# A change to a kernel

A Trainium2 kernel in Tile for eight cores. Each change is traced through the code before it is run; then its result is given, and at the end why.

## The inputs

From the reference program:

~~~python
kernel_name = 'mk_seq_preln_d1_jaxref_r8_ea5418'
~~~

The reference program's inputs, by name, type and shape, before any split over the cores:

~~~text
L0_attn_x: bfloat16 [2, 1024, 256]
L0_attn_W_K: bfloat16 [16, 128, 256]
L0_attn_W_Q: bfloat16 [16, 128, 256]
L0_attn_W_V: bfloat16 [16, 128, 256]
L0_attn_W_O: bfloat16 [256, 2048]
L0_ffn_router_weight: bfloat16 [32, 256]
L0_ffn_e_score_correction_bias: bfloat16 [32]
L0_ffn_gate_proj: bfloat16 [32, 128, 256]
L0_ffn_up_proj: bfloat16 [32, 128, 256]
L0_ffn_down_proj: bfloat16 [32, 256, 128]
L0_ffn_shared_gate: bfloat16 [256, 256]
L0_ffn_shared_up: bfloat16 [256, 256]
L0_ffn_shared_down: bfloat16 [256, 256]
~~~

## The kernel

This version passes the check below.

~~~python
import concourse.bass as bass
from concourse import mybir
from concourse.masks import make_identity
from contextlib import ExitStack
BF = mybir.dt.bfloat16
F32 = mybir.dt.float32
FH = mybir.dt.float16
ALU = mybir.AluOpType
ACTF = mybir.ActivationFunctionType
AX = mybir.AxisListType
ENG = mybir.EngineType
RG = [list(range(8))]
SCALE = 128 ** -0.5
SHIFT = -3.0
def input_shard_spec():
    return {}
def kernel(tc, ins, outs):
    nc = tc.nc
    x = ins["L0_attn_x"].rearrange("b t d -> (b t) d")
    out = outs[0].rearrange("b t d -> (b t) d")
    wq = ins["L0_attn_W_Q"].rearrange("h i d -> (h i) d")
    wk = ins["L0_attn_W_K"].rearrange("h i d -> (h i) d")
    wv = ins["L0_attn_W_V"].rearrange("h i d -> (h i) d")
    wo = ins["L0_attn_W_O"]
    rw = ins["L0_ffn_router_weight"]
    rb = ins["L0_ffn_e_score_correction_bias"]
    wg = ins["L0_ffn_gate_proj"].rearrange("e i d -> (e i) d")
    wu = ins["L0_ffn_up_proj"].rearrange("e i d -> (e i) d")
    wd = ins["L0_ffn_down_proj"].rearrange("e h i -> (e h) i")
    sg, su, sd = ins["L0_ffn_shared_gate"], ins["L0_ffn_shared_up"], ins["L0_ffn_shared_down"]
    V, A, G, PE = nc.vector, nc.scalar, nc.gpsimd, nc.tensor
    pid = nc.sync.partition_id()
    with ExitStack() as ctx:
        cp = ctx.enter_context(tc.sbuf_pool(name="cp", bufs=1))
        w2 = ctx.enter_context(tc.sbuf_pool(name="w2", bufs=2))
        hp = ctx.enter_context(tc.sbuf_pool(name="hp", bufs=4))
        dr = ctx.enter_context(tc.tile_pool(name="dr", bufs=1, space=bass.MemoryType.DRAM))
        pS = ctx.enter_context(tc.psum_pool(name="pS", bufs=3))
        pZ = ctx.enter_context(tc.psum_pool(name="pZ", bufs=3))
        pM = ctx.enter_context(tc.psum_pool(name="pM", bufs=2))
        ctx.enter_context(tc.manual_schedule(engines={ENG.PE, ENG.Activation, ENG.DVE, ENG.Pool, ENG.SP}))
        xs = []
        for c in range(4):
            t = cp.tile([128, 4, 256], BF, name=f"x{c}")
            A.dma_start(out=t[:], in_=x[c * 512:(c + 1) * 512, :].rearrange("(j p) d -> p j d", p=128))
            xs.append(t)
        def loadT(name, src, rows, cols):
            t = cp.tile([128, cols // 128, rows], BF, name=name)
            nc.sync.dma_start_transpose(out=t[:], in_=src)
            return t
        wqT = loadT("wqT", wq[bass.ds(pid * 256, 256), :], 256, 256)
        wkT = loadT("wkT", wk[bass.ds(pid * 256, 256), :], 256, 256)
        wvT = loadT("wvT", wv[bass.ds(pid * 256, 256), :], 256, 256)
        woT = loadT("woT", wo[:, bass.ds(pid * 256, 256)], 256, 256)
        mine = cp.tile([128, 3072], BF, name="mine")
        nc.sync.dma_start_transpose(out=mine[:, 0:1024].rearrange("p (a r) -> p a r", a=2), in_=wg[bass.ds(pid * 512, 512), :])
        nc.sync.dma_start_transpose(out=mine[:, 1024:2048].rearrange("p (a r) -> p a r", a=2), in_=wu[bass.ds(pid * 512, 512), :])
        nc.sync.dma_start_transpose(out=mine[:, 2048:3072].rearrange("p (a r) -> p a r", a=1), in_=wd[bass.ds(pid * 1024, 1024), :])
        xo = cp.tile([128, 2, 256], BF, name="xo")
        xv = x.rearrange("(T cc rp) d -> cc rp T d", T=2, cc=2)
        for cc in range(2):
            nc.sync.dma_start(out=xo[cc * 64:(cc + 1) * 64, :, :], in_=xv[cc][bass.ds(pid * 64, 64), :, :])
        bias = cp.tile([128, 32], BF, name="bias")
        nc.sync.dma_start(out=bias[:], in_=rb.rearrange("(o e) -> o e", o=1).broadcast_to([128, 32]))
        shn = []
        for nm, src in (("sgn", sg), ("sun", su), ("sdn", sd)):
            t = cp.tile([128, 2, 256], BF, name=nm)
            A.dma_start(out=t[:], in_=src.rearrange("(a p) d -> p a d", p=128))
            shn.append(t)
        rwn = cp.tile([32, 256], BF, name="rwn")
        A.dma_start(out=rwn[:], in_=rw[:, :])
        identh = cp.tile([128, 128], FH, name="identh")
        make_identity(nc, identh[:])
        mhalf = cp.tile([128, 4], F32, name="mhalf")
        G.memset(mhalf[:], -0.5)
        shift = cp.tile([128, 1], F32, name="shift")
        G.memset(shift[:], SHIFT)
        ident = cp.tile([128, 128], BF, name="ident")
        make_identity(nc, ident[:])
        vx = []
        for c in range(4):
            t = cp.tile([128, 4, 2, 129], FH, name=f"vx{c}")
            G.memset(t[:, :, :, 128:129], 1.0)
            vx.append(t)
        identf = cp.tile([128, 128], F32, name="identf")
        tri = cp.tile([128, 8, 8], F32, name="tri")
        rwf = cp.tile([128, 2, 32], F32, name="rwf")
        biasf = cp.tile([128, 32], F32, name="biasf")
        rall = cp.tile([128, 32], F32, name="rall")
        def late_consts():
            make_identity(nc, identf[:])
            G.memset(tri[:], 1.0)
            G.affine_select(out=tri[:], in_=tri[:], compare_op=ALU.is_gt, fill=0.0, base=0,
                            pattern=[[1, 8], [-1, 8]], channel_multiplier=0)
            G.tensor_copy(biasf[:], bias[:])
        xT = [cp.tile([128, 2, 512], FH, name=f"xT{c}") for c in range(4)]
        qT = [cp.tile([128, 2, 512], FH, name=f"qT{c}") for c in range(4)]
        kT = [cp.tile([128, 2, 512], FH, name=f"kT{c}") for c in range(4)]
        lnst = {}
        def ln_stats(c):
            st = w2.tile([128, 4, 6], F32, name="st")
            mv = w2.tile([128, 4, 2], F32, name="mv")
            ve = w2.tile([128, 4], F32, name="ve")
            rs = w2.tile([128, 4], F32, name="rs")
            for j in range(4):
                V.bn_stats(out=st[:, j, :], in_=xs[c][:, j, :])
            for j in range(4):
                V.bn_aggr(out=mv[:, j, :], in_=st[:, j, :])
            V.tensor_scalar_add(ve[:], mv[:, :, 1], 1e-5)
            G.tensor_tensor(out=rs[:], in0=ve[:], in1=mhalf[:], op=ALU.pow)
            lnst[c] = (mv, rs)
        def ln_apply(c):
            mv, rs = lnst[c]
            xn = w2.tile([128, 4, 256], FH, name="xn")
            for j in range(4):
                V.tensor_scalar(out=xn[:, j, :], in0=xs[c][:, j, :], scalar1=mv[:, j, 0:1], scalar2=rs[:, j:j + 1],
                                op0=ALU.subtract, op1=ALU.mult)
            p = pM.tile([128, 2, 512], FH, name="m")
            for j in range(4):
                for kb in range(2):
                    PE.transpose(p[:, kb, j * 128:(j + 1) * 128], xn[:, j, kb * 128:(kb + 1) * 128], identh[:])
            V.tensor_copy(xT[c][:], p[:])
        def qkv_unit(c, u):
            p = pS.tile([128, 512], F32, name="S")
            if u < 4:
                w, dst = ((wqT, qT), (wkT, kT))[u // 2]
                h = u % 2
                for kb in range(2):
                    PE.matmul(p[:], lhsT=w[:, kb, h * 128:(h + 1) * 128], rhs=xT[c][:, kb, :], start=kb == 0, stop=kb == 1)
                A.copy(dst[c][:, h, :], p[:])
            else:
                for jj in range(2):
                    j = (u - 4) * 2 + jj
                    for kb in range(2):
                        PE.matmul(p[:, jj * 256:(jj + 1) * 256], lhsT=xT[c][:, kb, j * 128:(j + 1) * 128], rhs=wvT[:, kb, :],
                                  start=kb == 0, stop=kb == 1)
                V.tensor_copy(vx[c][:, (u - 4) * 2:(u - 3) * 2, :, 0:128], p[:].rearrange("p (j h e) -> p j h e", j=2, h=2))
        shT = []
        def shared_T(i):
            p = pM.tile([128, 2, 256], BF, name="m")
            for a in range(2):
                for kb in range(2):
                    PE.transpose(p[:, kb, a * 128:(a + 1) * 128], shn[i][:, a, kb * 128:(kb + 1) * 128], ident[:])
            t = cp.tile([128, 2, 256], BF, name=f"shT{i}")
            A.copy(t[:], p[:])
            shT.append(t)
        def router_T():
            p = pM.tile([128, 2, 32], BF, name="m")
            for kb in range(2):
                PE.transpose(p[:, kb, :], rwn[:, kb * 128:(kb + 1) * 128], ident[0:32, 0:32])
            A.copy(rwf[:], p[:])
        def s_step(c, h, u):
            s = pS.tile([128, 512], F32, name="S")
            e = hp.tile([128, 512], FH, name="P")
            P = []
            off = 0
            if u < 0:
                kbs = [(c - 1, u + 4)]
            else:
                kbs = [(c, 0)] if u == 0 else [(c, 1)] if u == 1 else [(c, 2), (c, 3)]
            for kc, kb in kbs:
                q0 = kb if kc == c else 0
                n = 512 - q0 * 128
                PE.matmul(s[:, off:off + n], lhsT=kT[kc][:, h, kb * 128:(kb + 1) * 128], rhs=qT[c][:, h, q0 * 128:],
                          start=True, stop=True)
                P.append((e, off, kc, kb, q0))
                off += n
            A.activation(out=e[:, 0:off], in_=s[:, 0:off], func=ACTF.Exp, scale=SCALE, bias=shift[:])
            if u == 2:
                dv = e[:, 0:512].rearrange("p (a b) -> p a b", a=2)[:, :, 0:128]
                G.affine_select(out=dv, in_=dv, compare_op=ALU.is_ge, fill=0.0, base=0,
                                pattern=[[0, 2], [1, 128]], channel_multiplier=-1)
            elif u >= 0:
                dv = e[:, 0:128]
                G.affine_select(out=dv, in_=dv, compare_op=ALU.is_ge, fill=0.0, base=0,
                                pattern=[[1, 128]], channel_multiplier=-1)
            return P
        zst = {}
        def av_step(c, h, P):
            for e, off, kc, kb, q0 in P:
                for qt in range(q0, 4):
                    b = qt // 2
                    first = (c, h, b) not in zst
                    if first:
                        zst[(c, h, b)] = pZ.tile([128, 2, 129], F32, name="z")
                    z = zst[(c, h, b)]
                    PE.matmul(z[:, qt % 2, :], lhsT=e[:, off + (qt - q0) * 128:off + (qt - q0 + 1) * 128],
                              rhs=vx[kc][:, kb, h, :], start=first, stop=(kc == c and kb == qt), skip_group_check=True)
        zsb = {}
        def z_evac(c, h, b):
            z = zst.pop((c, h, b))
            i = (c * 2 + h) * 4 + b * 2
            r = rall[:, i:i + 2].unsqueeze(2)
            V.reciprocal(r, z[:, :, 128:129])
            zs = w2.tile([128, 2, 128], FH, name=f"zs{b}")
            V.tensor_tensor(out=zs[:], in0=z[:, :, 0:128], in1=r.to_broadcast([128, 2, 128]), op=ALU.mult)
            zsb[(c, h, b)] = zs
        zTs = {}
        def z_tr(c, h):
            p = pM.tile([128, 512], FH, name="m")
            for qt in range(4):
                PE.transpose(p[:, qt * 128:(qt + 1) * 128], zsb[(c, h, qt // 2)][:, qt % 2, :], identh[:])
            zT = w2.tile([128, 512], FH, name=f"zT{h}")
            V.tensor_copy(zT[:], p[:])
            zTs[(c, h)] = zT
        parts = [cp.tile([128, 4, 256], FH, name=f"part{c}") for c in range(4)]
        def oproj(c, hf):
            p = pS.tile([128, 512], F32, name="S")
            for q in range(2):
                qt = hf * 2 + q
                for h in range(2):
                    PE.matmul(p[:, q * 256:(q + 1) * 256], lhsT=zTs[(c, h)][:].rearrange("p (a f) -> p f a", f=4)[:, qt, :],
                              rhs=woT[:, h, :], start=h == 0, stop=h == 1)
            V.tensor_copy(parts[c][:, hf * 2:hf * 2 + 2, :].rearrange("p a b -> p (a b)"), p[:])
        res = [cp.tile([128, 256], FH, name=f"res{T}") for T in range(2)]
        def reduce_chunk(c):
            part = parts[c]
            dst = res[c // 2][(c % 2) * 64:(c % 2) * 64 + 64, :]
            with tc.collective(replica_groups=RG, shared_outs=[dst], shared_ins=[part[:]], sems=1, stream=f"r{c}") as cc_:
                (recv,) = cc_.sems
                inc = cc_.remote_dma_broadcast_einops(dst, part[:], remote_sem=recv, reduce="R (S t) j d -> S (t j) d",
                                                      op=ALU.add)
                cc_.wait_inc(recv, inc, acquire=[dst], acquire_for_writing=[part[:]])
        info = [{}, {}]
        def route_a(T):
            x1 = cp.tile([128, 256], F32, name=f"x1_{T}")
            V.tensor_tensor(out=x1[:], in0=res[T][:], in1=xo[:, T, :], op=ALU.add)
            st = w2.tile([128, 6], F32, name="st2")
            mv = w2.tile([128, 2], F32, name="mv2")
            ve = w2.tile([128, 1], F32, name="ve2")
            rs = w2.tile([128, 1], F32, name="rs2")
            V.bn_stats(out=st[:], in_=x1[:])
            V.bn_aggr(out=mv[:], in_=st[:])
            V.tensor_scalar_add(ve[:], mv[:, 1:2], 1e-5)
            G.tensor_tensor(out=rs[:], in0=ve[:], in1=mhalf[:, 0:1], op=ALU.pow)
            xn = w2.tile([128, 256], F32, name="xn2")
            V.tensor_scalar(out=xn[:], in0=x1[:], scalar1=mv[:, 0:1], scalar2=rs[:], op0=ALU.subtract, op1=ALU.mult)
            info[T].update(x1=x1, xn=xn)
        def route_b(T):
            xn = info[T]["xn"]
            p = pM.tile([128, 2, 128], F32, name="m")
            for kb in range(2):
                PE.transpose(p[:, kb, :], xn[:, kb * 128:(kb + 1) * 128], identf[:])
            xnf = w2.tile([128, 2, 128], F32, name="xnf")
            xnb = cp.tile([128, 2, 128], BF, name=f"xnb{T}")
            V.tensor_copy(xnf[:], p[:])
            V.tensor_copy(xnb[:], p[:])
            info[T].update(xnf=xnf, xnb=xnb)
        def route_c(T):
            xnf = info[T]["xnf"]
            lg = pM.tile([128, 32], F32, name="m")
            for kb in range(2):
                PE.matmul(lg[:], lhsT=xnf[:, kb, :], rhs=rwf[:, kb, :], start=kb == 0, stop=kb == 1)
            en = w2.tile([128, 32], F32, name="en")
            A.activation(out=en[:], in_=lg[:], func=ACTF.Exp, scale=-1.0)
            info[T].update(en=en)
        def route_d(T):
            en = info[T]["en"]
            den = w2.tile([128, 32], F32, name="den")
            V.tensor_scalar_add(den[:], en[:], 1.0)
            sc = w2.tile([128, 32], F32, name="sc")
            V.reciprocal(sc[:], den[:])
            sb = w2.tile([128, 32], F32, name="sb")
            V.tensor_tensor(out=sb[:], in0=sc[:], in1=biasf[:], op=ALU.add)
            s4 = sb[:].rearrange("p (g a b) -> p g a b", g=8, a=2)
            mx = w2.tile([128, 8, 2], F32, name="mx")
            sm = w2.tile([128, 8, 2], F32, name="sm")
            V.tensor_tensor(out=mx[:], in0=s4[:, :, :, 0], in1=s4[:, :, :, 1], op=ALU.max)
            V.tensor_tensor(out=sm[:], in0=s4[:, :, :, 0], in1=s4[:, :, :, 1], op=ALU.add)
            g1 = w2.tile([128, 8], F32, name="g1")
            g2 = w2.tile([128, 8], F32, name="g2")
            gs = w2.tile([128, 8], F32, name="gs")
            V.tensor_tensor(out=g1[:], in0=mx[:, :, 0], in1=mx[:, :, 1], op=ALU.add)
            V.tensor_tensor(out=g2[:], in0=sm[:, :, 0], in1=sm[:, :, 1], op=ALU.max)
            V.tensor_tensor(out=gs[:], in0=g1[:], in1=g2[:], op=ALU.max)
            ga = w2.tile([128, 8, 8], F32, name="ga")
            gb = w2.tile([128, 8, 8], F32, name="gb")
            gi = gs[:].unsqueeze(2).to_broadcast([128, 8, 8])
            gj = gs[:].unsqueeze(1).to_broadcast([128, 8, 8])
            V.tensor_tensor(out=ga[:], in0=gj, in1=gi, op=ALU.is_gt)
            V.tensor_tensor(out=gb[:], in0=gj, in1=gi, op=ALU.is_equal)
            V.tensor_tensor(out=gb[:], in0=gb[:], in1=tri[:], op=ALU.mult)
            V.tensor_tensor(out=ga[:], in0=ga[:], in1=gb[:], op=ALU.add)
            rk = w2.tile([128, 8], F32, name="rk")
            V.tensor_reduce(out=rk[:], in_=ga[:], axis=AX.X, op=ALU.add)
            gm = w2.tile([128, 8], F32, name="gm")
            V.tensor_scalar(out=gm[:], in0=rk[:], scalar1=3.5, scalar2=None, op0=ALU.is_lt)
            ms = w2.tile([128, 8, 4], F32, name="ms")
            V.tensor_tensor(out=ms[:], in0=sb[:].rearrange("p (g e) -> p g e", g=8),
                            in1=gm[:].unsqueeze(2).to_broadcast([128, 8, 4]), op=ALU.mult)
            msf = ms[:].rearrange("p g e -> p (g e)")
            V.tensor_scalar_add(msf, msf, 0.0)
            m8 = w2.tile([128, 8], F32, name="m8")
            V.max(out=m8[:], in_=msf)
            mr = w2.tile([128, 32], F32, name="mr")
            V.match_replace(out=mr[:], in_to_replace=m8[:], in_values=msf, imm_value=-3e38)
            w = w2.tile([128, 32], F32, name="w")
            V.tensor_scalar(out=w[:], in0=mr[:], scalar1=-2e38, scalar2=None, op0=ALU.is_lt)
            V.tensor_tensor(out=w[:], in0=w[:], in1=sc[:], op=ALU.mult)
            ws = w2.tile([128, 1], F32, name="ws")
            V.tensor_reduce(out=ws[:], in_=w[:], axis=AX.X, op=ALU.add)
            V.tensor_scalar_add(ws[:], ws[:], 1e-20)
            V.reciprocal(ws[:], ws[:])
            cb = w2.tile([128, 32], BF, name="cb")
            V.tensor_scalar(out=cb[:], in0=w[:], scalar1=ws[:], scalar2=2.5, op0=ALU.mult, op1=ALU.mult)
            info[T].update(cb=cb)
        def route_e(T):
            pt = pM.tile([32, 128], BF, name="m")
            PE.transpose(pt[:], info[T]["cb"][:], ident[:])
            ct = w2.tile([32, 128], BF, name="ct")
            V.tensor_copy(ct[:], pt[:])
            cd = dr.tile([1, 4096], BF, name=f"cd{T}")
            nc.sync.dma_start(out=cd[:].rearrange("o (e t) -> (o e) t", e=32), in_=ct[:])
            cB = cp.tile([128, 32, 128], BF, name=f"cB{T}")
            nc.sync.dma_start(out=cB[:].rearrange("p e t -> p (e t)"), in_=cd[:].broadcast_to([128, 4096]))
            info[T].update(cB=cB)
        ylive = {}
        def gu_step(T, R):
            ne = 2 if R is None else 4
            n = ne * 128
            xnb = info[T]["xnb"]
            g = pS.tile([128, 512], F32, name="S")
            u = pZ.tile([128, 512], F32, name="z")
            for dst, si, base in ((g, 0, 0), (u, 1, 1024)):
                for e in range(ne):
                    for kb in range(2):
                        lw = shT[si][:, kb, e * 128:(e + 1) * 128] if R is None else \
                            gall[:, R, base + kb * 512 + e * 128:base + kb * 512 + (e + 1) * 128]
                        PE.matmul(dst[:, e * 128:(e + 1) * 128], lhsT=lw, rhs=xnb[:, kb, :], start=kb == 0, stop=kb == 1)
            s = hp.tile([128, 512], BF, name="s")
            A.activation(out=s[:, 0:n], in_=g[:, 0:n], func=ACTF.Silu)
            hh = hp.tile([128, 512], BF, name="hh")
            V.tensor_tensor(out=hh[:, 0:n], in0=s[:, 0:n], in1=u[:, 0:n], op=ALU.mult)
            if R is not None:
                hc = hp.tile([128, 512], BF, name="hc")
                V.tensor_tensor(out=hc[:], in0=hh[:], in1=info[T]["cB"][:, R * 4:(R + 1) * 4, :].rearrange("p e t -> p (e t)"), op=ALU.mult)
                hh = hc
            return hh
        def down_step(T, R, hh, first, last):
            ne = 2 if R is None else 4
            if first:
                ylive[T] = pZ.tile([128, 256], F32, name="z")
            y = ylive[T]
            for e in range(ne):
                rhs = shT[2][:, e, :] if R is None else gall[:, R, 2048 + e * 256:2048 + (e + 1) * 256]
                PE.matmul(y[:], lhsT=hh[:, e * 128:(e + 1) * 128], rhs=rhs, start=first and e == 0, stop=last and e == ne - 1)
        def finish(T):
            o = w2.tile([128, 256], BF, name="o")
            V.tensor_tensor(out=o[:], in0=ylive[T][:], in1=info[T]["x1"][:], op=ALU.add)
            oall = cp.tile([128, 8, 256], BF, name=f"oall{T}")
            with tc.collective(replica_groups=RG, shared_outs=[oall[:]], sems=1, stream=f"o{T}") as cc_:
                (recv,) = cc_.sems
                inc = cc_.remote_dma_broadcast_einops(oall[:], o[:], remote_sem=recv, repeat="R p f -> S p R f")
                cc_.wait_inc(recv, inc, acquire=[oall[:]])
            ov = out.rearrange("(T cc R p) d -> T cc p R d", T=2, cc=2, R=8)
            for cc in range(2):
                eng = nc.sync if cc == 0 else A
                eng.dma_start(out=ov[T, cc], in_=oall[cc * 64:(cc + 1) * 64, :, :])
        ln_stats(0)
        ln_apply(0)
        ln_stats(1)
        ln_apply(1)
        for u in (0, 2, 1, 3, 4, 5):
            qkv_unit(0, u)
        for i in range(3):
            shared_T(i)
        router_T()
        gall = cp.tile([128, 8, 3072], BF, name="gall")
        with tc.collective(replica_groups=RG, shared_outs=[gall[:]], sems=1, stream="w") as cc_:
            (recv,) = cc_.sems
            inc = cc_.remote_dma_broadcast_einops(gall[:], mine[:], remote_sem=recv, repeat="R p f -> S p R f")
            cc_.wait_inc(recv, inc, acquire=[gall[:]])
        late_consts()
        steps = []
        for c in range(4):
            for h in range(2):
                for u in ([-4, -3, -2, -1] if c % 2 else []) + [0, 1, 2]:
                    steps.append((c, h, u))
        first_of = {c: min(i for i, s in enumerate(steps) if s[0] == c) for c in range(4)}
        due = {}
        def at(i, fn):
            due.setdefault(i, []).append(fn)
        order = (0, 2, 1, 3, 4, 5)
        for n, u in enumerate(order):
            at(n, lambda u=u: qkv_unit(1, u))
        at(first_of[1] + 0, lambda: ln_stats(2))
        at(first_of[1] + 2, lambda: ln_apply(2))
        for n, u in enumerate(order):
            at(first_of[1] + 4 + n, lambda u=u: qkv_unit(2, u))
        at(first_of[1] + 8, lambda: ln_stats(3))
        at(first_of[1] + 11, lambda: ln_apply(3))
        for n, u in enumerate(order):
            at(first_of[2] + n, lambda u=u: qkv_unit(3, u))
        f3 = first_of[3]
        at(f3 + 2, lambda: route_a(0))
        at(f3 + 4, lambda: route_b(0))
        at(f3 + 5, lambda: route_c(0))
        at(f3 + 6, lambda: route_d(0))
        at(f3 + 8, lambda: route_e(0))
        for c in range(4):
            for h in range(2):
                last = max(i for i, s in enumerate(steps) if s[:2] == (c, h))
                at(last + 1, lambda c=c, h=h: z_evac(c, h, 0))
                at(last + 2, lambda c=c, h=h: z_evac(c, h, 1))
                fin = c == 3 and h == 1
                at(last + (3 if fin else 4), lambda c=c, h=h: z_tr(c, h))
                if h == 1:
                    at(last + (4 if fin else 5), lambda c=c: oproj(c, 0))
                    at(last + (4 if fin else 6), lambda c=c: oproj(c, 1))
                    at(last + (5 if fin else 8), lambda c=c: reduce_chunk(c))
        n = len(steps)
        ffn = []
        for T in range(2):
            for R in [None] + list(range(8)):
                ffn.append((T, R))
        LOOK = 2
        Ps, hhs = {}, {}
        total = n + 2
        i = 0
        nf = len(ffn)
        f0 = n - 0
        at(f0 + 6, lambda: route_a(1))
        at(f0 + 7, lambda: route_b(1))
        at(f0 + 7, lambda: route_c(1))
        at(f0 + 8, lambda: route_d(1))
        at(f0 + 8, lambda: route_e(1))
        for i in range(max(n + 2, f0 + nf + LOOK)):
            if i < n:
                Ps[i] = s_step(*steps[i])
            j = i - f0
            if 0 <= j < nf:
                hhs[j] = gu_step(*ffn[j])
            if 0 <= i - 2 < n:
                c, h, u = steps[i - 2]
                av_step(c, h, Ps.pop(i - 2))
            if 0 <= j - LOOK < nf:
                T, R = ffn[j - LOOK]
                down_step(T, R, hhs.pop(j - LOOK), R is None, R == 7)
                if R == 7:
                    finish(T)
            for fn in due.pop(i, []):
                fn()
        assert not due, due
~~~

## The check

Each version is built for the chip and then run in the instruction-level simulator with its race detector on. The run must end, and the outputs must be finite and agree with the reference within bounds. A version can fail by a data race, a semaphore race, a deadlock, NaN or inf, wrong values, a read of memory that it has not written, or a refusal by the build. The simulator fills memory that was never written with NaN and refuses most reads of bytes that still belong to an earlier tile. Tile gives a tile its slot at its first write; tiles of one tag take their slots in the order in which the code first writes them, while other ready work may be reordered; a deadlock over slots is found when the kernel is built. The race detector takes semaphore waits and drains, with what follows from them, as order. Queue order serves between TensorE's matmuls and transposes, except in the row-tile case below; on another engine it does not order a compute instruction's write after an earlier compute instruction's read, whatever the distance. It also counts as data races, when nothing orders them, two engines on one PSUM bank and 32-partition quadrant, reads included; two matmuls from different row tiles of one tiling mode into one bank and quadrant; and two Pool instructions in which different Q7 cores both read or both write the same 16 partitions, the cores being counted from each operand's start partition. A wait on an engine's compute instruction covers its earlier compute instructions. Most reads of SBUF or PSUM bytes last written under another tensor's name are refused, padding included.

## Change 1, to the kernel above

~~~diff
--- before.py
+++ after.py
@@ -34,24 +34,27 @@
         cp = ctx.enter_context(tc.sbuf_pool(name="cp", bufs=1))
         w2 = ctx.enter_context(tc.sbuf_pool(name="w2", bufs=2))
         hp = ctx.enter_context(tc.sbuf_pool(name="hp", bufs=4))
+        hq = ctx.enter_context(tc.sbuf_pool(name="hq", bufs=8))
         dr = ctx.enter_context(tc.tile_pool(name="dr", bufs=1, space=bass.MemoryType.DRAM))
         pS = ctx.enter_context(tc.psum_pool(name="pS", bufs=3))
         pZ = ctx.enter_context(tc.psum_pool(name="pZ", bufs=3))
         pM = ctx.enter_context(tc.psum_pool(name="pM", bufs=2))
         ctx.enter_context(tc.manual_schedule(engines={ENG.PE, ENG.Activation, ENG.DVE, ENG.Pool, ENG.SP}))
-        xs = []
-        for c in range(4):
-            t = cp.tile([128, 4, 256], BF, name=f"x{c}")
-            A.dma_start(out=t[:], in_=x[c * 512:(c + 1) * 512, :].rearrange("(j p) d -> p j d", p=128))
-            xs.append(t)
+        xs = [cp.tile([128, 4, 256], BF, name=f"x{c}") for c in range(4)]
+        def load_x(eng, c):
+            eng.dma_start(out=xs[c][:], in_=x[c * 512:(c + 1) * 512, :].rearrange("(j p) d -> p j d", p=128))
         def loadT(name, src, rows, cols):
             t = cp.tile([128, cols // 128, rows], BF, name=name)
             nc.sync.dma_start_transpose(out=t[:], in_=src)
             return t
+        load_x(A, 0)
+        load_x(A, 1)
         wqT = loadT("wqT", wq[bass.ds(pid * 256, 256), :], 256, 256)
         wkT = loadT("wkT", wk[bass.ds(pid * 256, 256), :], 256, 256)
         wvT = loadT("wvT", wv[bass.ds(pid * 256, 256), :], 256, 256)
+        load_x(nc.sync, 2)
         woT = loadT("woT", wo[:, bass.ds(pid * 256, 256)], 256, 256)
+        load_x(nc.sync, 3)
         mine = cp.tile([128, 3072], BF, name="mine")
         nc.sync.dma_start_transpose(out=mine[:, 0:1024].rearrange("p (a r) -> p a r", a=2), in_=wg[bass.ds(pid * 512, 512), :])
         nc.sync.dma_start_transpose(out=mine[:, 1024:2048].rearrange("p (a r) -> p a r", a=2), in_=wu[bass.ds(pid * 512, 512), :])
@@ -255,6 +258,9 @@
             A.activation(out=en[:], in_=lg[:], func=ACTF.Exp, scale=-1.0)
             info[T].update(en=en)
         def route_d(T):
+            for _ in route_parts(T):
+                pass
+        def route_parts(T):
             en = info[T]["en"]
             den = w2.tile([128, 32], F32, name="den")
             V.tensor_scalar_add(den[:], en[:], 1.0)
@@ -267,12 +273,14 @@
             sm = w2.tile([128, 8, 2], F32, name="sm")
             V.tensor_tensor(out=mx[:], in0=s4[:, :, :, 0], in1=s4[:, :, :, 1], op=ALU.max)
             V.tensor_tensor(out=sm[:], in0=s4[:, :, :, 0], in1=s4[:, :, :, 1], op=ALU.add)
+            yield
             g1 = w2.tile([128, 8], F32, name="g1")
             g2 = w2.tile([128, 8], F32, name="g2")
             gs = w2.tile([128, 8], F32, name="gs")
             V.tensor_tensor(out=g1[:], in0=mx[:, :, 0], in1=mx[:, :, 1], op=ALU.add)
             V.tensor_tensor(out=g2[:], in0=sm[:, :, 0], in1=sm[:, :, 1], op=ALU.max)
             V.tensor_tensor(out=gs[:], in0=g1[:], in1=g2[:], op=ALU.max)
+            yield
             ga = w2.tile([128, 8, 8], F32, name="ga")
             gb = w2.tile([128, 8, 8], F32, name="gb")
             gi = gs[:].unsqueeze(2).to_broadcast([128, 8, 8])
@@ -281,6 +289,7 @@
             V.tensor_tensor(out=gb[:], in0=gj, in1=gi, op=ALU.is_equal)
             V.tensor_tensor(out=gb[:], in0=gb[:], in1=tri[:], op=ALU.mult)
             V.tensor_tensor(out=ga[:], in0=ga[:], in1=gb[:], op=ALU.add)
+            yield
             rk = w2.tile([128, 8], F32, name="rk")
             V.tensor_reduce(out=rk[:], in_=ga[:], axis=AX.X, op=ALU.add)
             gm = w2.tile([128, 8], F32, name="gm")
@@ -290,6 +299,7 @@
                             in1=gm[:].unsqueeze(2).to_broadcast([128, 8, 4]), op=ALU.mult)
             msf = ms[:].rearrange("p g e -> p (g e)")
             V.tensor_scalar_add(msf, msf, 0.0)
+            yield
             m8 = w2.tile([128, 8], F32, name="m8")
             V.max(out=m8[:], in_=msf)
             mr = w2.tile([128, 32], F32, name="mr")
@@ -297,6 +307,7 @@
             w = w2.tile([128, 32], F32, name="w")
             V.tensor_scalar(out=w[:], in0=mr[:], scalar1=-2e38, scalar2=None, op0=ALU.is_lt)
             V.tensor_tensor(out=w[:], in0=w[:], in1=sc[:], op=ALU.mult)
+            yield
             ws = w2.tile([128, 1], F32, name="ws")
             V.tensor_reduce(out=ws[:], in_=w[:], axis=AX.X, op=ALU.add)
             V.tensor_scalar_add(ws[:], ws[:], 1e-20)
@@ -329,13 +340,15 @@
                         PE.matmul(dst[:, e * 128:(e + 1) * 128], lhsT=lw, rhs=xnb[:, kb, :], start=kb == 0, stop=kb == 1)
             s = hp.tile([128, 512], BF, name="s")
             A.activation(out=s[:, 0:n], in_=g[:, 0:n], func=ACTF.Silu)
-            hh = hp.tile([128, 512], BF, name="hh")
+            hh = hq.tile([128, 512], BF, name="hh")
             V.tensor_tensor(out=hh[:, 0:n], in0=s[:, 0:n], in1=u[:, 0:n], op=ALU.mult)
-            if R is not None:
-                hc = hp.tile([128, 512], BF, name="hc")
-                V.tensor_tensor(out=hc[:], in0=hh[:], in1=info[T]["cB"][:, R * 4:(R + 1) * 4, :].rearrange("p e t -> p (e t)"), op=ALU.mult)
-                hh = hc
             return hh
+        def c_step(T, R, hh):
+            if R is None:
+                return hh
+            hc = hp.tile([128, 512], BF, name="hc")
+            V.tensor_tensor(out=hc[:], in0=hh[:], in1=info[T]["cB"][:, R * 4:(R + 1) * 4, :].rearrange("p e t -> p (e t)"), op=ALU.mult)
+            return hc
         def down_step(T, R, hh, first, last):
             ne = 2 if R is None else 4
             if first:
@@ -357,14 +370,11 @@
                 eng = nc.sync if cc == 0 else A
                 eng.dma_start(out=ov[T, cc], in_=oall[cc * 64:(cc + 1) * 64, :, :])
         ln_stats(0)
+        ln_stats(1)
         ln_apply(0)
-        ln_stats(1)
-        ln_apply(1)
         for u in (0, 2, 1, 3, 4, 5):
             qkv_unit(0, u)
-        for i in range(3):
-            shared_T(i)
-        router_T()
+        ln_apply(1)
         gall = cp.tile([128, 8, 3072], BF, name="gall")
         with tc.collective(replica_groups=RG, shared_outs=[gall[:]], sems=1, stream="w") as cc_:
             (recv,) = cc_.sems
@@ -392,11 +402,19 @@
         for n, u in enumerate(order):
             at(first_of[2] + n, lambda u=u: qkv_unit(3, u))
         f3 = first_of[3]
-        at(f3 + 2, lambda: route_a(0))
-        at(f3 + 4, lambda: route_b(0))
-        at(f3 + 5, lambda: route_c(0))
-        at(f3 + 6, lambda: route_d(0))
-        at(f3 + 8, lambda: route_e(0))
+        for i in range(3):
+            at(first_of[1] + 1 + i, lambda i=i: shared_T(i))
+        at(first_of[1] + 5, router_T)
+        at(f3 + 3, lambda: route_a(0))
+        at(f3 + 5, lambda: route_b(0))
+        at(f3 + 7, lambda: route_c(0))
+        def part(T):
+            if "gen" not in info[T]:
+                info[T]["gen"] = route_parts(T)
+            next(info[T]["gen"], None)
+        for k in range(6):
+            at(f3 + 8 + k, lambda: part(0))
+        at(f3 + 14, lambda: route_e(0))
         for c in range(4):
             for h in range(2):
                 last = max(i for i, s in enumerate(steps) if s[:2] == (c, h))
@@ -413,18 +431,17 @@
         for T in range(2):
             for R in [None] + list(range(8)):
                 ffn.append((T, R))
-        LOOK = 2
         Ps, hhs = {}, {}
-        total = n + 2
-        i = 0
         nf = len(ffn)
-        f0 = n - 0
+        f0 = n
         at(f0 + 6, lambda: route_a(1))
         at(f0 + 7, lambda: route_b(1))
         at(f0 + 7, lambda: route_c(1))
-        at(f0 + 8, lambda: route_d(1))
-        at(f0 + 8, lambda: route_e(1))
-        for i in range(max(n + 2, f0 + nf + LOOK)):
+        for k in range(6):
+            at(f0 + 8 + k // 3, lambda: part(1))
+        at(f0 + 9, lambda: route_e(1))
+        LOOK = [2, 6]
+        for i in range(f0 + nf + LOOK[1]):
             if i < n:
                 Ps[i] = s_step(*steps[i])
             j = i - f0
@@ -433,11 +450,13 @@
             if 0 <= i - 2 < n:
                 c, h, u = steps[i - 2]
                 av_step(c, h, Ps.pop(i - 2))
-            if 0 <= j - LOOK < nf:
-                T, R = ffn[j - LOOK]
-                down_step(T, R, hhs.pop(j - LOOK), R is None, R == 7)
-                if R == 7:
-                    finish(T)
+            for T in range(2):
+                jj = j - LOOK[T]
+                if T * 9 <= jj < T * 9 + 9:
+                    R = ffn[jj][1]
+                    down_step(T, R, c_step(T, R, hhs.pop(jj)), R is None, R == 7)
+                    if R == 7:
+                        finish(T)
             for fn in due.pop(i, []):
                 fn()
         assert not due, due
~~~

### Trace

1. The hunks, in order.
- Pools: a new SBUF pool `hq`, bufs=8.
- Loads: `xs` is created as a list. x0 and x1 load on ACT. x2 loads on SP before `woT`, x3 on SP after it.
- Router: `route_d`'s body becomes the generator `route_parts` with five `yield`s.
- FFN: tag `hh` moves from `hp` (4 slots) to `hq` (8). The `hc` multiply moves into `c_step`.
- Prologue: `ln_stats(1)` precedes `ln_apply(0)`; `ln_apply(1)` follows `qkv_unit(0, ·)`. `shared_T` and `router_T` leave the prologue.
- Schedule: those transposes and the route(0) stages get new step numbers.
- Main loop: `LOOK` becomes `[2, 6]`, with a per-T down step and a new range.

2. Step numbers. Chunks 0 and 2 have 2×3 steps, chunks 1 and 3 have 2×7. So n = 40, `first_of` = 0, 6, 20, 26, and f3 = 26.

3. Loads. Each `xs[c]` is a separate tile in `cp`, filled whole by one DMA under its own name. `ln_stats(2)` runs at step 6 and `ln_stats(3)` at 14, both emitted after the loads, so Tile inserts the wait on each DMA. Do plain copies between SP transposes matter? The Trainium skill's DMA page forbids two transposing streams in flight from different queues and says that a transpose next to ordinary DMAs needs nothing. All transposes stay on SP. This closes.

4. LayerNorm slots. Tags `mv` and `rs` in `w2` have two slots. Can `ln_stats(1)` before `ln_apply(0)` overwrite chunk 0's statistics? Chunk 0 takes one slot and chunk 1 the other. The third user, `ln_stats(2)`, comes at step 6, after `ln_apply(0)` and `ln_apply(1)` were emitted. `ln_stats(3)` at 14 follows `ln_apply(2)` at 8, and `ln_apply(3)` is at 17. At most two pairs are live.

5. Who writes `xT[1]` before it is read? `ln_apply(1)` is still in the prologue, and `qkv_unit(1, ·)` runs in the dues of steps 0 to 5. The first score that reads `qT[1]` is step 6. `qkv_unit(0, ·)` reads only `xT[0]`. Closed.

6. Moved transposes. `shared_T(0..2)` run at 7, 8, 9 and `router_T` at 11. They append to `shT` in order 0, 1, 2 because `i=i` is bound. The first reader of `shT` is `gu_step(0, None)` at step 40; `rwf` is read in `route_c(0)` at 33. Sources `shn` and `rwn` are ACT loads from the start. Their PSUM tiles use `pM` tag `m`, two slots, each copied out in the same call, so no slot is held across a later allocation. At step 8 `ln_apply(2)` and `shared_T(1)` share the tag, one after the other, each closed by its own copy.

7. Route for T=0. `reduce_chunk(0)` is at 5+8 = 13 and `reduce_chunk(1)` at 19+8 = 27. `route_a(0)` at 29 reads both halves of `res[0]` after that. `route_b` is at 31, `route_c` at 33, the parts at 34 to 39, `route_e` at 40. Five yields make six segments, and six `next(..., None)` calls are scheduled. The sixth reaches `info[T].update(cb=cb)` and returns the default. `en` is fetched at the first `next`, when `route_c` has stored it. The lambdas use no `k`.

8. Can tiles held across yields lose their slots? `sc` lives from part 1 to part 5, `ms` from part 4 to 5, `w` from 5 to 6. Their tags occur only in `route_parts`, and T=1 starts at 48, taking second slots. `xn2`, `xnf` and `en` likewise have one tile per T. Interleaved z and LayerNorm tiles carry other tags.

9. Route for T=1. For c=3, h=1, last = 39: `z_tr` at 42, `oproj` at 43, `reduce_chunk(3)` at 44; `reduce_chunk(2)` is at 33. `route_a(1)` is at 46, b and c at 47. `8 + k // 3` gives three parts at 48 and three at 49. `route_e(1)` is also at 49, registered after the parts, and dues run in registration order, so `cb` exists. `gu_step` j=9 is at step 49, before that step's dues, and needs only `xnb` from 47.

10. FFN loop. T=0: jj 0 to 8 come at j = 2 to 10, steps 42 to 50. The first `c_step` with R=0 is at 43, after `route_e(0)` at 40 made `cB`. T=1: jj 9 to 17 come at j = 15 to 23, steps 55 to 63. R=0 is at 56, after 49. The range is 40+18+6 = 64, so step 63 runs, and `finish(1)` with it. Every `hhs[jj]` was stored six steps before its pop. For R=None, `hh` has 256 columns written and `down_step` reads e = 0, 1, the same 256.

11. Slots of `hh`: is 8 enough for a lag of 6? At step 49 the allocation of hh9 meets hh7 and hh8 live. At 55 hh9 to hh15 are live, seven tiles; hh9 is then read by the down step. At 56 hh10 to hh16 are live, again seven. hh16 and hh17 reuse slots whose last readers were emitted earlier, so each release precedes the claim in program order. With the old four slots this would have been a cycle; with eight it is not. Tag `hc` is written and then read in the same step.

12. PSUM tag `z`, three slots. At 40, z(3,1,0) and z(3,1,1) are live and `u` takes the third. Step 39 (u=2) touches only qt 2 and 3, so evacuating b=0 at 40 follows its last matmul; b=1 is evacuated at 41. At 42 `u` is followed by `y` for T=0, which lives until `finish(0)` at 50. `y` for T=1 starts at 55, while `u` ends at 57. Each `u` is consumed inside `gu_step` by the `hh` multiply, leaving at most `y` and two `u`s. `y` has a bank of its own, so `start` at its first matmul clears no neighbouring group.

13. Could DVE order make a cycle across engines? DVE may block at 46 in `route_a(1)` on the remote reduction, and PE may then stall on a `u` slot. The reduction's inputs come from `oproj` at 43, emitted earlier on every engine, and the collectives keep the order w, r0 to r3, o0, o1 on all cores. No wait points forward in the code.

14. DVE operands. `c_step` multiplies two bf16 SBUF tiles, both from partition 0, so the quadrant warning on two SBUF inputs does not apply. Reuse of an `hh` slot after a PE or DVE read gets Tile's semaphore, as it is a tile release.

15. SBUF. `hq` adds 8 KiB and `hp` loses 4. The rough total: `cp` about 144 KiB (gall 48, x/q/k 24, cB 16), `w2` about 18, `hp` 12, `hq` 8; about 182 KiB against the Trainium skill's SBUF figure of roughly 208 usable. Staging inside the collective helper is not printed, but 26 KiB is left.

16. Weighing. No fault was found. The riskiest new access is the delayed read of `hh` for T=1, six steps after its write; it closes on `hq` with `bufs=8` against seven live tiles. Next is the split router, which closes on six `next` calls for five yields, with `route_e` registered last. The forecast is that the version passes, with the unprinted collective internals as the remaining doubt.

Verdict before the run: it passes the check (chance of passing: 89 in 100).

### Result

The version passed the check.

## Why change 1 passed

A near version read memory that it had not written, or went out of bounds:

~~~text
concourse.bass_interp.WorkerFailure: Worker process crashed during simulation: 1 (exit code 1), 6 (exit code 1)
Worker 1 raised RuntimeError: Attempt to read data for sbuf tensor res0_197 (id: 50) accessed memory that's partially uninitialized
(The other workers' errors are in this exception's `raised`, and on stderr.)
~~~

From that version to this one:

~~~diff
--- before.py
+++ after.py
@@ -406,7 +406,7 @@
             at(first_of[1] + 1 + i, lambda i=i: shared_T(i))
         at(first_of[1] + 5, router_T)
-        at(f3 + 1, lambda: route_a(0))
-        at(f3 + 4, lambda: route_b(0))
-        at(f3 + 6, lambda: route_c(0))
+        at(f3 + 3, lambda: route_a(0))
+        at(f3 + 5, lambda: route_b(0))
+        at(f3 + 7, lambda: route_c(0))
         def part(T):
             if "gen" not in info[T]:
@@ -414,5 +414,5 @@
             next(info[T]["gen"], None)
         for k in range(6):
-            at(f3 + 7 + k, lambda: part(0))
+            at(f3 + 8 + k, lambda: part(0))
         at(f3 + 14, lambda: route_e(0))
         for c in range(4):
~~~

The change moves `route_a(0)`, whose `V.tensor_tensor(out=x1[:], in0=res[T][:], ...)` reads all 128 partitions of `res[0]`. `reduce_chunk(0)` fills the first 64 and `reduce_chunk(1)` the other 64. The second call is due at 19 + 8 = 27. Here `at(f3 + 3, lambda: route_a(0))` gives 26 + 3 = 29, so the read is emitted after it.

The near version had `f3 + 1` = 27, the same step. `due` runs its functions in registration order, and the route lines are registered before the loop that registers `reduce_chunk`. There `route_a(0)` was emitted first, with partitions 64 to 127 never written. That fits the message: `res0_197` is "partially uninitialized". The message names the tensor but no instruction; in the printed code the `x1` addition is the only read of `res`.

The deciding rule comes from the tools' settled behaviour: `cc_.wait_inc(..., acquire=[dst], ...)` makes this core's later reads and writes of `dst` wait and executes nothing itself. A read emitted earlier does not wait for that reduction.

The kernel before the change had `f3 + 2` = 28, also past 27. `route_a(1)` at 46 follows `reduce_chunk(3)` at 44.

The trace in hindsight. Step 7 decided it: `reduce_chunk(1)` at 27, `route_a(0)` at 29, "reads both halves of `res[0]` after that". Step 9 does the same for T=1, 44 before 46.

Step 10 is false in "Every `hhs[jj]` was stored six steps before its pop": with `LOOK = [2, 6]` the lag is two steps for T=0 and six for T=1. Its conclusion stands.

Step 16 named the delayed `hh` read as riskiest. The near run failed on `res0`, which step 7 had already closed. Steps 15 and 16 left the collective helper's internals open; the pass settles that for the simulator, not for a chip (not run).

To carry over. When a change renumbers steps in a table of due functions, compare each reader's step with the step of every collective that fills part of its tile. Where the steps are equal, check registration order, because a `wait_inc` with `acquire` guards only the reads and writes emitted after it.
